# A change to a kernel

A Trainium2 kernel in raw Bass. Each change is traced through the code before it is run; then its result is given, and at the end why.

## The inputs

From the reference program:

~~~python
kernel_name = 'mk_xattn_ffn_d1_seqx_r4_db7af0'
~~~

The reference program's inputs, by name, type and shape:

~~~text
x: float32 [8, 256, 256]
ctx_1024: float32 [8, 77, 256]
itok_BxS_0_1023: int32 [8, 256]
itok_BxS2_0_2047: int32 [8, 77]
L0_xattn_q1_w: float32 [256, 256]
L0_xattn_q2_w: float32 [256, 256]
L0_xattn_kv1_w: float32 [512, 256]
L0_xattn_kv2_w: float32 [512, 256]
L0_xattn_proj_w: float32 [256, 256]
L0_xattn_proj_b: float32 [256]
L0_xattn_norm_w: float32 [256]
L0_xattn_lambda_1: float32 [1, 16, 1, 1]
L0_xattn_lambda_2: float32 [1, 16, 1, 1]
L0_ffn_gate_w: float32 [8, 256]
L0_ffn_gate_up_proj: float32 [8, 2048, 256]
L0_ffn_down_proj: float32 [8, 256, 1024]
~~~

## The kernel

This version passes the check below. Parts that the changes do not touch are left out, as marked.

~~~python
from contextlib import ExitStack
import numpy as np
import concourse.bass as bass
from concourse import mybir
F32 = mybir.dt.float32
BF16 = mybir.dt.bfloat16
F16 = mybir.dt.float16
I32 = mybir.dt.int32
U32 = mybir.dt.uint32
ALU = mybir.AluOpType
ACT = mybir.ActivationFunctionType
AX = mybir.AxisListType
P = 128
B, S, D = 8, 256, 256
SK = 77
H, HD = 16, 16
E, FF = 8, 1024
T = B * S
TT = T // P
TPB = S // P
KC = D // P
# ... lines 22 to 25 left out
NTP = NS * SUB
# ... lines 27 to 31 left out
KW = BG * SK
W1N, W2N = KC * 2 * FF, FC * D
EW = 2 * (W1N + W2N)
# ... lines 35 to 39 left out
LATE = [(n, half * CH // 2) for n in range(EARLY * NCH, E * NCH - 2) for half in range(2)]
# ... lines 41 to 43 left out
FILL = [FC * s + c for s, chunks in enumerate(((3, 4, 5, 6), (1, 3, 5, 6), (1, 3, 5, 6, 7), (1, 3, 5, 6, 7), (1, 2, 3, 5, 6, 7), (1, 2, 3, 5, 6, 7), (1, 2, 3, 4))) for c in chunks]
# ... lines 45 to 49 left out
def moe_attention_kernel(nc, x, ctxT, wqT, wkT, wvT, projT, proj_b, norm_w, lam1, lam2, gateT, w1, w2, out):
    ctx = ExitStack()
    with ctx:
        def sb(name, shape, dt):
            return ctx.enter_context(nc.sbuf_tensor(name, shape, dt))
        def sem(name):
            return ctx.enter_context(nc.semaphore(name))
# ... lines 57 to 75 left out
        big = carver(late, 3 * EW)
        att = carver(FB[:, :], 3072)
        setup = carver(tail, EW)
        qst = [big(H * S, BF16).rearrange("p (h q) -> p h q", h=H) for _ in range(2)]
        kst = [big(H * 2 * SK, BF16).rearrange("p (h n) -> p h n", h=H) for _ in range(2)]
        VWP = H * VW + 16
        vp = big(B * VWP).rearrange("p (b n) -> p b n", b=B)
        wq_sb = big(KC * 2 * D).rearrange("p (k n) -> p k n", k=KC)
        bias_bc = big(D)
        gate_sb = big(KC * E).rearrange("p (k n) -> p k n", k=KC)
        bn = big(TPB * 2 * 6).rearrange("p (w t n) -> p w t n", w=2, t=TPB)
        mv = big(TPB * 2 * 2).rearrange("p (w t n) -> p w t n", w=2, t=TPB)
        veps = big(TPB * 3).rearrange("p (w t) -> p w t", w=3)
        rstd = big(TPB * 3).rearrange("p (w t) -> p w t", w=3)
        big(36)
        x2 = big(TPB * D).rearrange("p (t n) -> p t n", t=TPB)
        xmid = big(TPB * D).rearrange("p (t n) -> p t n", t=TPB)
        x2s = big(TPB * 2 * D, BF16).rearrange("p (t s n) -> p t s n", t=TPB, s=2)
        ql = big(4 * S, BF16).rearrange("p (m n) -> p m n", m=4)
        pj_sb = big(KC * D).rearrange("p (k n) -> p k n", k=KC)
        ots = big(4 * 512).rearrange("p (g n) -> p g n", g=4)
        xa = big(TPB * D).rearrange("p (t n) -> p t n", t=TPB)
        xd = big(TPB * D).rearrange("p (t n) -> p t n", t=TPB)
        mT = big(S, BF16)
        o_ab = big(TPB * 2 * D).rearrange("p (t a n) -> p t a n", t=TPB, a=2)
        o_sb = o_ab[:, :, 0, :]
        mx = big(TPB * 2 * H).rearrange("p (t a h) -> p t a h", t=TPB, a=2)
        mneg = big(TPB * 2 * 2 * H, BF16).rearrange("p (t a s h) -> p t a s h", t=TPB, s=2, a=2)
# ... lines 104 to 113 stand in the diff
        ctx_sb = setup(KC * B * SK).rearrange("p (k n) -> p k n", k=KC)
        kh = [setup(4 * KW, BF16).rearrange("p (m n) -> p m n", m=4) for _ in range(2)]
        kl = [setup(4 * KW, BF16).rearrange("p (m n) -> p m n", m=4) for _ in range(2)]
        after = carver(tail, 2 * W1N)
        oT, x2T, sq_junk = after(KC * P), after(KC * P), after(D)
        split = [after(2 * CH, BF16).rearrange("p (s n) -> p s n", s=2) for _ in range(2)]
        r_rank = after(E)
        r_iota = after(P)
        r_tok = after(TT)
# ... lines 123 to 158 left out
        r_past, r_here, r_left = (rt(NS * E).rearrange("p (i e) -> p i e", e=E) for _ in range(3))
        r_last = rt(E)
        r_exf, r_lenf = rt(NS), rt(NS)
        ffb = carver(FB[:, :], 13312)
        xg = [ffb(2 * D, BF16) for _ in range(2)]
        xgT = [ffb(4 * CAP, BF16).rearrange("p (c n) -> p c n", c=4) for _ in range(2)]
        hid = [ffb(CAP) for _ in range(2)]
        hT = [ffb(2 * CAP, BF16).rearrange("p (s n) -> p s n", s=2) for _ in range(3)]
        yT = ffb(KC * CAP).rearrange("p (k n) -> p k n", k=KC)
# ... lines 168 to 173 stand in the diff
        r_idx = te(FB[:, 7424:7424 + 2 * TT * E].bitcast(U32))
        banks = ctx.enter_context(nc.psum_tensor("bank", [P, 8, 512], F32))
        bank = [banks[:, i, :] for i in range(8)]
        sc_bank, st_bank, v_bank, ot_bank = bank[0:2], bank[2:4], bank[4:6], bank[4]
        k_bank = [bank[0:4], [*bank[4:6], *bank[2:4]]]
        A5, A6, A7 = bank[5], bank[6], bank[7]
        up_bank, turn_bank = [bank[0:2], bank[2:4]], bank[7]
        first_bank = bank[6], bank[7], bank[5], bank[0]
        def turned_bank(n):
# ... lines 183 to 186 left out
        qd = [nc.dram_tensor(f"q_parts{p}", [2, QROWS, H, S], BF16, kind="Internal").ap() for p in range(2)]
        kd = [nc.dram_tensor(f"k_parts{n}", [2, 3 * HD, H, KW], BF16, kind="Internal").ap() for n in range(2)]
        xs = nc.dram_tensor("x_parts", [T + SUB * P, 2 * D], BF16, kind="Internal").ap()
# ... lines 190 to 193 left out
        wq_in = sem("wq_in")
# ... lines 195 to 203 left out
        v_mm = sem("v_mm")
        v_ready = sem("v_ready")
        zero_ready = sem("zero_ready")
        vp_ready = sem("vp_ready")
        pj_ready = sem("pj_ready")
        stack0_ready = sem("stack0_ready")
        stack1_ready = sem("stack1_ready")
        xa_in = sem("xa_in")
        x1_in = sem("x1_in")
        ln1_stats = sem("ln1_stats")
# ... lines 214 to 219 stand in the diff
        qh_ready = sem("qh_ready")
        ql_ready = sem("ql_ready")
        qd_out = sem("qd_out")
        sc_mm = sem("sc_mm")
        mx_ready = sem("mx_ready")
        mneg_ready = sem("mneg_ready")
        mt_mm = sem("mt_mm")
        mT_ready = sem("mT_ready")
        m_in = sem("m_in")
# ... lines 229 to 283 left out
        kst_in = [[sem(f"kst_in{p}{half}") for half in range(2)] for p in range(2)]
        qst_in = [[sem(f"qst_in{p}{half}") for half in range(2)] for p in range(2)]
# ... lines 286 to 291 left out
        late_hi = sem("late_hi")
        neg_ready = sem("neg_ready")
        diff_mm = sem("diff_mm")
        diff_ready = sem("diff_ready")
        late_lo = sem("late_lo")
        y_out = [sem(f"y_out{p}") for p in range(2)]
        xg_in = [sem(f"xg_in{p}") for p in range(2)]
        xg_first = [sem(f"xg_first{p}") for p in range(2)]
        block = ctx.enter_context(nc.Block())
# ... lines 301 to 326 stand in the diff
        PE_END = (("X2", Z), ("DT", Z + 2), ("DT", Z + 3), ("X2", Z + 1), ("LG", Z), ("OT", Z + 2), ("PJ", Z + 2), ("OT", Z + 3), ("LG", Z + 1),
                  ("PJ", Z + 3), ("X2", Z + 2), ("X2", Z + 3), ("LG", Z + 2), ("LG", Z + 3))
        ACT_END = (("C2", Z), ("XH", Z), ("XH", Z + 1), ("SQ", Z + 2), ("OC", Z + 2), ("C2", Z + 1), ("SQ", Z + 3), ("OC", Z + 3), ("C2", Z + 2),
                   ("XH", Z + 2), ("C2", Z + 3), ("XH", Z + 3))
        DVE_END = (("N2", Z + 1), ("XL", Z), ("DV", Z + 2), ("DV", Z + 3), ("LC", Z), ("P1", Z + 2), ("P2", Z + 2), ("LC", Z + 1), ("P1", Z + 3),
                   ("P2", Z + 3), ("XL", Z + 1), ("N2", Z + 2), ("N2", Z + 3), ("XL", Z + 2), ("LC", Z + 2), ("XL", Z + 3), ("LC", Z + 3))
        END_BANK = {("X2", Z + 1): 0, ("LG", Z): 1, ("PJ", Z + 3): 0, ("LG", Z + 1): 4, ("OT", Z + 3): 6, ("X2", Z + 2): 5, ("LG", Z + 2): 2,
                    ("X2", Z + 3): 6, ("LG", Z + 3): 1}
        def bank_no(kind, n):
            return END_BANK.get((kind, n), {"OT": 5, "PJ": 7, "X2": 7, "LG": 5}[kind])
        def steps(plan, end=None):
            rest = []
            for b in range(B + 3):
                for kind, i, ahead in plan:
                    if FIRST.get(kind, 0) <= b + ahead < B:
# ... lines 342 to 355 left out
        def score_group(g):
            u, t = g // 2, g % 2
            return t, range(3 * u, min(3 * u + 3, H))
# ... lines 359 to 381 left out
        def _(sp):
            def load_x(b):
                if b > 1:
                    sp.wait_ge(xn_ready, 2 * b if b > 2 else 2)
                sp.dma_start(xd if b == 1 else xa, x[b * S:(b + 1) * S, :].rearrange("(t p) n -> p t n", p=P)).then_inc(x1_in if b == 1 else xa_in, 16)
# ... lines 387 to 390 left out
            for k in range(KC):
                sp.dma_start(wq_sb[:, k, :], wqT[k * P:(k + 1) * P, :]).then_inc(wq_in, 16)
# ... lines 393 to 405 left out
            def load_late(j):
                n, at = LATE[j]
                if j < LSTG:
                    sp.wait_ge(pv_mm, H * B)
                elif j < LSTG + NU:
# ... lines 411 to 416 left out
            def stack_out(dst, r, parts, a, done):
                rows = dst[a, r * HD:(r + 1) * HD].rearrange("d (j half) n -> j d (half n)", half=2)
                src = parts[:, 2 * a:2 * a + 2, :].rearrange("p m n -> p (m n)")
                sp.dma_start(rows, src).then_inc(done, 16)
            def queries_out(b, a):
                if b >= 2:
                    for half in range(2):
                        sp.wait_ge(qst_in[b % 2][half], 32 * (b // 2))
# ... lines 425 to 430 left out
            def keys_in(b, half):
                heads = slice(half * H // 2, (half + 1) * H // 2)
                if b >= 2:
                    sp.wait_ge(st_mm, H * (b - 2) + (half + 1) * H // 2)
                for a in range(2):
                    n = b % BG * SK
                    sp.dma_start(kst[b % 2][64 * a:64 * a + 3 * HD, heads, a * SK:(a + 1) * SK],
                                 kd[b // BG][a, :, heads, n:n + SK]).then_inc(kst_in[b % 2][half], 16)
            def queries_in(b, half):
                heads = slice(half * H // 2, (half + 1) * H // 2)
                sp.wait_ge(qd_out, 96 * (b + 1))
                for a in range(2):
                    sp.dma_start(qst[b % 2][64 * a:64 * a + QROWS, heads, :], qd[b % 2][a, :, heads, :]).then_inc(qst_in[b % 2][half], 16)
            def shifts(b):
# ... lines 445 to 450 stand in the diff
                    sp.dma_start(qd[p][a, 3 * HD:QROWS, :, :].rearrange("r h q -> r (h q)"),
                                 qst[0][0:2].rearrange("p h q -> p (h q)")).then_inc(zq_out, 16)
            for n in range(STG):
                load_piece(n)
            def keys_out(n, a):
                sp.wait_ge(kh_ready, 4 * n + 2 * a + 2)
                stack_out(kd[n], 0, kh[n], a, kd_out[n])
                sp.wait_ge(kl_ready, 4 * n + 2 * a + 2)
                stack_out(kd[n], 1, kl[n], a, kd_out[n])
# ... lines 460 to 466 left out
            for a in range(2):
                rows = slice(64 * a, 64 * a + 2 * HD), slice(64 * a + 2 * HD, 64 * a + 3 * HD)
# ... lines 469 to 471 left out
            for half in range(2):
                queries_in(0, half)
# ... lines 474 to 481 left out
            for half in range(2):
                keys_in(1, half)
            for half in range(2):
                queries_in(1, half)
# ... lines 486 to 492 left out
                sp.dma_start(xs[T + i * P:T + (i + 1) * P, :], o_sb[:, 0, :].bitcast(BF16)).then_inc(pads_out, 16)
                sp.dma_start(out[T + i * P:T + (i + 1) * P, :], o_sb[:, 0, :]).then_inc(pads_out, 16)
            sp.wait_ge(kd_out[1], 16 * 6)
            for kind, i, b in steps(SP_PLAN):
                r = b * S + i * P
                if kind == "QI":
                    keys_in(b, i)
                    queries_in(b, i)
                if kind == "QOH":
# ... lines 502 to 507 stand in the diff
                    shifts(b)
                if kind == "XD":
                    sp.wait_ge(*((xm1_ready, TPB * b) if b > 0 else (xn_ready, 2 * TPB)))
                    sp.dma_start(xd, x[b * S:(b + 1) * S, :].rearrange("(t p) n -> p t n", p=P)).then_inc(xd_in, 16)
                if kind == "OO":
                    sp.wait_ge(xm_ready, TPB * b + i + 1)
                    sp.dma_start(out[r:r + P, :], xmid[:, i, :]).then_inc(xm_out[i], 16)
                if kind == "XD" and b == B - 1:
                    for j in range(LSTG):
                        load_late(j)
                if kind == "OX":
                    sp.wait_ge(x2l_ready, TPB * b + i + 1)
                    sp.dma_start(xs[r:r + P, :], x2s[:, i].rearrange("p s n -> p (s n)")).then_inc(x2_out[i], 16)
                if kind == "W" and piece_of(b, i) is not None and piece_of(b, i) >= SPLIT_FIRST + STG:
# ... lines 522 to 537 left out
            for s in range(NS - 1):
                for half in range(2):
                    for i in range(2):
                        turn_tile(s + 1, 2 * half + i)
                    if s == E - 2 and half == 1:
                        park_in()
                    for j in range(NU, len(LATE)):
                        if FC * s + (0, 3)[half] <= due[j] < FC * s + (3, FC)[half]:
                            load_late(j)
        @block.gpsimd
        def _(pool):
            pool_count = [0]
            def step(ins, n=pool_count):
                ins.then_inc(pool_step, 1)
# ... lines 552 to 557 left out
            def lo_part(n, quarter):
                hi, lo = parts(n)
                c = slice(quarter * CH // 4, (quarter + 1) * CH // 4)
                pool.wait_ge(w_hi, n + 1)
                nc.gpsimd.tensor_tensor(lo[:, c], stage[n % STG][:, c], hi[:, c], ALU.subtract).then_inc(w_lo, 1)
            def routing_constants():
# ... lines 564 to 575 left out
                for j, size in enumerate(CANDS):
# ... lines 577 to 592 left out
            pool.wait_ge(xn_ready, TPB)
# ... lines 594 to 596 left out
                pool.dma_start(normw[:, k:k + 1], norm_w[k * P:(k + 1) * P, :]).then_inc(smalls_in, 16)
            pool.dma_start(bias_bc, proj_b.partition_broadcast(P)).then_inc(smalls_in, 16)
            pool.dma_start(lams[:, 0, :], lam1.partition_broadcast(P)).then_inc(smalls_in, 16)
            pool.dma_start(lams[:, 1, :], lam2.partition_broadcast(P)).then_inc(smalls_in, 16)
            step(nc.gpsimd.memset(kst[1].rearrange("p h n -> p (h n)").bitcast(F32), 0.0))
            nc.gpsimd.memset(kst[1][32:64, :, 0:SK], 1.0).then_inc(stack1_ready, 1)
            nc.gpsimd.memset(kst[1][96:128, :, SK:2 * SK], 1.0).then_inc(stack1_ready, 1)
            pool.wait_ge(stack1_ready, 3)
            ln1(1)
            ln1(2)
# ... lines 607 to 618 stand in the diff
                if kind == "R2":
                    add_epsilon(1, i, mv[:, 1, i, 1:2], ln2_stats, TPB * b + i, 1.0, 1e-5, ln2_var)
                    inverse_root(1, i, ln2_var, TPB * b + i, ln2_rstd)
                if kind == "L" and piece_of(b, i // 4) is not None:
                    lo_part(piece_of(b, i // 4), i % 4)
            for i in range(TPB):
                pool.wait_ge(xm_out[i], 16 * B)
                pool.wait_ge(x2_out[i], 16 * B)
            pool.wait_ge(route_a, 1)
            step(nc.gpsimd.tensor_scalar(r_sum, r_exp, 1.0, None, ALU.add))
# ... lines 629 to 631 left out
            nc.gpsimd.tensor_tensor(r_wl, r_w, r_wh, ALU.subtract).then_inc(parts_ready, 1)
# ... lines 633 to 668 left out
        def _(act):
            def hi_part(n):
                act.wait_ge(stage_in[n % STG], 16 * (n // STG + 1))
                if n == EARLY * NCH:
                    act.wait_ge(v_ready, B)
                    keys_written(act)
                nc.scalar.activation(parts(n)[0], stage[n % STG], ACT.Copy).then_inc(w_hi, 1)
            def xnT_copy(b):
                act.wait_ge(xt_mm, b + 1)
# ... lines 678 to 683 stand in the diff
                    act.wait_ge(qd_out, 96 * b)
                nc.scalar.activation(qh[:, 2 * a:2 * a + 2, :].rearrange("p m n -> p (m n)"), (A6, A7)[a][:, :], ACT.Copy).then_inc(qh_ready, 1)
            def mt_copy(b):
# ... lines 687 to 693 stand in the diff
                if n >= 8:
                    act.wait_ge(pv_mm, 4 * (n // 4 - 1))
                nc.scalar.activation(pr[n % 8][0:SK, :], st_bank[h % 2][0:SK, :], ACT.Exp).then_inc(p_ready, 1)
            def ots_copy(b, g):
                act.wait_ge(pv_mm, H * b + 4 * g + 4)
                if TPB * b > 0:
                    act.wait_ge(dt_mm, TPB * b)
                nc.scalar.activation(ots[:, g, :], ot_bank[:, :], ACT.Copy).then_inc(ots_ready, 1)
            def square(n, i):
# ... lines 703 to 706 left out
            def oT_copy(n):
# ... lines 708 to 710 left out
                nc.scalar.activation(oT, bank[bank_no("OT", n)][:, 0:KC * P], ACT.Copy).then_inc(oT_ready, 1)
            def x2_hi(b, i):
# ... lines 713 to 715 left out
                nc.scalar.activation(x2s[:, i, 0, :], x2[:, i, :], ACT.Copy).then_inc(x2h_ready, 1)
            def x2T_copy(n):
# ... lines 718 to 720 left out
                elif n > 0:
                    act.wait_ge(lg_mm, n)
                nc.scalar.activation(x2T_of(n), bank[bank_no("X2", n)][:, 0:KC * P], ACT.Copy).then_inc(x2T_ready, 1)
            def keys_hi(n, m):
                act.wait_ge(kv_mm, 4 * n + m + 1)
                nc.scalar.activation(kh[n][:, m, :], k_bank[n][m][:, 0:KW], ACT.Copy, scale=SCALE).then_inc(kh_ready, 1)
            def values(b):
# ... lines 728 to 730 left out
                v = vp[0:SK, b, 0:H * VW].rearrange("p (h d) -> p h d", h=H)[:, :, 0:HD]
                nc.scalar.activation(v, v_bank[b % 2][0:SK, 0:D].rearrange("p (h d) -> p h d", h=H), ACT.Copy).then_inc(v_ready, 1)
            xnT_copy(0)
            for m in range(4):
                keys_hi(0, m)
            for a in range(2):
                q_hi(0, a)
            for m in range(4):
                keys_hi(1, m)
            xnT_copy(1)
            values(0)
            values(1)
            q_hi(1, 0)
# ... lines 744 to 749 stand in the diff
            values(4)
            values(5)
            mt_copy(0)
            act.wait_ge(mT_ready, 1)
            for a in range(2):
                act.dma_start(qst[0][64 * a + 48:64 * a + 50, :, :], mT[2 * H * a:2 * H * (a + 1), :]).then_inc(m_in, 16)
            values(6)
            values(7)
            q_hi(2, 0)
            q_hi(2, 1)
            exp(0, 0)
            def late_hi_part(j):
                act.wait_ge(late_in[j % LSTG], 16 * (j // LSTG + 1))
                nc.scalar.activation(late_parts(j)[0], late_stage[j % LSTG], ACT.Copy).then_inc(late_hi, 1)
            def difference(j):
                act.wait_ge(diff_mm, j + 1)
                nc.scalar.activation(late_parts(j)[1], bank[(3, 4)[j % 2]][:, :], ACT.Copy).then_inc(diff_ready, 1)
            keys_written(act)
            for kind, i, b in steps(ACT_PLAN, ACT_END):
                n = TPB * b + i
                if kind == "E":
                    exp(b, i)
                    if b == 0 and i in (2, 4):
# ... lines 773 to 780 stand in the diff
                    mt_copy(b)
                if kind == "SQ":
                    square(n, i)
                if kind == "OC":
                    oT_copy(n)
                if kind == "XH":
                    x2_hi(b, i)
                if kind == "C2":
                    x2T_copy(n)
                if kind == "H" and piece_of(b, i) is not None:
                    hi_part(piece_of(b, i))
            def xgT_copy(i):
                act.wait_ge(xgt_mm, i + 1)
                nc.scalar.activation(xgT[0][:, :, i * P:(i + 1) * P], first_bank[i][:, 0:2 * P].bitcast(BF16).rearrange("p (c n) -> p c n", c=4),
                                     ACT.Copy).then_inc(xgT_by_act, 1)
# ... lines 796 to 813 left out
            def hidden_hi(k):
# ... lines 815 to 817 left out
                nc.scalar.activation(hT[k % 3][:, 0, :], hid[k % 2], ACT.Copy).then_inc(hi_ready, 1)
            def yT_copy(s, kc):
# ... lines 820 to 822 left out
                nc.scalar.activation(yT[:, kc, :], y_bank(s, kc)[:, :], ACT.Copy).then_inc(yT_ready[kc], 1)
# ... lines 824 to 837 left out
        def _(dve):
            count = [0]
            def step(ins):
                count[0] += 1
                ins.then_inc(dve_step, 1)
                dve.wait_ge(dve_step, count[0])
            def x_of(b):
                return xd if b == 1 else xa
            def ln1_stats_of(b):
                dve.wait_ge(*((x1_in, 16) if b == 1 else (xa_in, 16 * max(b, 1))))
                for t in range(TPB):
                    if b > 0:
                        dve.wait_ge(xn_ready, TPB * b)
                    step(nc.vector.bn_stats(bn[:, 0, t, :], x_of(b)[:, t, :]))
                    nc.vector.bn_aggr(mv[:, 0, t, :], bn[:, 0, t, :]).then_inc(ln1_stats, 1)
# ... lines 853 to 859 stand in the diff
            for n in range(3):
                nc.vector.memset(bank[n][:, (462, 462, 308)[n]:512], 0.0).then_inc(bank_ready, 1)
            ln1_stats_of(0)
            ln1_norm(0)
            nc.vector.memset(qst[0].rearrange("p h q -> p (h q)").bitcast(F32), 0.0).then_inc(stack0_ready, 1)
            nc.vector.memset(o_sb[:, 0, :], 0.0).then_inc(zero_ready, 1)
            def keys_lo(n, m):
                dve.wait_ge(kh_ready, 4 * n + m + 1)
                nc.vector.scalar_tensor_tensor(out=kl[n][:, m, :], in0=k_bank[n][m][:, 0:KW], scalar=SCALE, in1=kh[n][:, m, :],
                                               op0=ALU.mult, op1=ALU.subtract).then_inc(kl_ready, 1)
# ... lines 870 to 875 left out
            nc.vector.memset(vp[:, :, 0:H * VW].rearrange("p b (h d) -> p b h d", h=H)[:, :, :, HD], 1.0).then_inc(vp_ready, 1)
            nc.vector.memset(vp[:, :, H * VW:VWP], 1.0).then_inc(vp_ready, 1)
            keys_lo(0, 3)
            ln1_stats_of(1)
            def q_lo(b, a):
                dve.wait_ge(qh_ready, 2 * b + a + 1)
                m = slice(2 * a, 2 * a + 2)
                nc.vector.tensor_tensor(ql[:, m, :].rearrange("p m n -> p (m n)"), (A6, A7)[a][:, :], qh[:, m, :].rearrange("p m n -> p (m n)"),
                                        ALU.subtract).then_inc(ql_ready, 1)
# ... lines 885 to 890 left out
            def negate(b):
# ... lines 892 to 897 left out
                nc.vector.scalar_tensor_tensor(out=lo, in0=src, scalar=-1.0, in1=hi,
                                               op0=ALU.mult, op1=ALU.subtract).then_inc(mneg_ready, 1)
# ... lines 900 to 915 left out
            step(nc.vector.tensor_tensor(lams[:, 2, :], lams[:, 1, :], lams[:, 0, :], ALU.subtract))
# ... lines 917 to 919 left out
            for kind, i, b in steps(DVE_PLAN, DVE_END):
                n = TPB * b + i
                if kind == "LS":
                    ln1_stats_of(b)
                if kind == "LN":
                    ln1_norm(b)
                if kind == "QL":
                    q_lo(b, i)
                if kind == "MX":
                    maxima(b, i)
                if kind == "NEG":
                    negate(b)
                if kind == "DV":
# ... lines 933 to 936 left out
                    u = u.rearrange("p a (h d) -> p a h d", h=H)
# ... lines 938 to 941 left out
                    step(nc.vector.tensor_tensor(o_ab[:, i].rearrange("p a (h d) -> p a h d", h=H), u[:, :, :, 0:HD],
                                                 rc.unsqueeze(3).broadcast_to([P, 2, H, HD]), ALU.mult))
                    nc.vector.tensor_tensor(o_sb[:, i, :], o_ab[:, i, 0, :], o_ab[:, i, 1, :], ALU.add).then_inc(o_ready, 1)
                if kind == "P1":
# ... lines 946 to 950 left out
                    nc.vector.scalar_tensor_tensor(out=xmid[:, i, :], in0=bank[bank_no("PJ", n)][:, 0:D], scalar=rstd[:, 2, i:i + 1], in1=xd[:, i, :],
                                                   op0=ALU.mult, op1=ALU.add).then_inc(xm1_ready, 1)
                if kind == "P2":
# ... lines 954 to 958 left out
                if kind == "N2":
# ... lines 960 to 963 left out
                    nc.vector.tensor_scalar(x2[:, i, :], xmid[:, i, :], mv[:, 1, i, 0:1], rstd[:, 1, i:i + 1],
                                            ALU.subtract, ALU.mult).then_inc(x2_ready, 1)
                if kind == "XL":
                    dve.wait_ge(x2h_ready, n + 1)
                    nc.vector.tensor_tensor(x2s[:, i, 1, :], x2[:, i, :], x2s[:, i, 0, :], ALU.subtract).then_inc(x2l_ready, 1)
                if kind == "LC":
                    if n == TT - 5:
# ... lines 971 to 976 left out
                        for c in range(2):
                            g = slice(c * TT // JL, (c + 1) * TT // JL)
                            nc.vector.tensor_copy(r_toks[:, g, :], r_tok.rearrange("p (g j) -> p g j", j=JL))
                    dve.wait_ge(lg_mm, n + 1)
                    token_logits = bank[bank_no("LG", n)][:, 0:E]
# ... lines 982 to 991 left out
            nc.vector.tensor_tensor(r_diff, r_max[:, :, 1], r_max[:, :, 0], ALU.subtract).then_inc(route_d, 1)
# ... lines 993 to 1011 left out
            step(nc.vector.tensor_tensor(r_start, r_end, r_nt, ALU.subtract))
# ... lines 1013 to 1026 left out
            for q in range(RG):
                G = 2 * TT // JL // RG
                g = slice(q * G, (q + 1) * G)
# ... lines 1030 to 1039 left out
            for q in range(RG):
                g = slice(q * G, (q + 1) * G)
# ... lines 1042 to 1049 left out
            step(nc.vector.tensor_tensor(r_here, r_here, r_past, ALU.subtract))
# ... lines 1051 to 1053 left out
            step(nc.vector.tensor_tensor(r_left, every(r_last), r_left, ALU.subtract))
# ... lines 1055 to 1068 left out
            def hidden_lo(k):
                dve.wait_ge(hi_ready, k + 1)
                nc.vector.tensor_tensor(hT[k % 3][:, 1, :], hid[k % 2], hT[k % 3][:, 0, :], ALU.subtract).then_inc(lo_ready, 1)
# ... lines 1072 to 1076 left out
            def result(c):
# ... lines 1078 to 1080 left out
                elif c >= LAST + 2:
                    dve.wait_ge(y_out[c % 2], 16 * (c // 2 - 1))
                elif c >= 2:
                    dve.wait_ge(y_out[c % 2], 16 * (c // 2))
                turned = turned_bank(c // 2)[:, c % 2 * D:(c % 2 + 1) * D]
                nc.vector.tensor_scalar(result_tile(c), turned, slot_w[:, c:c + 1], None, ALU.mult).then_inc(y_ready, 1)
            def late_lo_part(j):
                dve.wait_ge(late_hi, j + 1)
                hi, lo = late_parts(j)
                nc.vector.tensor_tensor(lo, late_stage[j % LSTG], hi, ALU.subtract).then_inc(late_lo, 1)
# ... lines 1091 to 1111 left out
        def _(pe):
            taken = {n: None for n in range(8)}
            def bank_for(n, sem_name, value):
                if taken[n]:
                    pe.wait_ge(*taken[n])
                taken[n] = (sem_name, value)
                return bank[n]
            pe.wait_ge(const_ready, 1)
            def transposed_x(b):
                pe.wait_ge(xn_ready, TPB * (b + 1))
                A = bank_for(6, xnT_ready, b + 1)
                for k in range(KC):
                    for t in range(TPB):
# ... lines 1125 to 1135 stand in the diff
                ins.then_inc(q_mm, 1)
            def scores_for_max(b, g):
                t, heads = score_group(g)
                if g == 0:
                    pe.wait_ge(kl_ready, 4)
                if g % 4 == 0 and g < 8:
                    pe.wait_ge(qst_in[b % 2][g // 4], 32 * (b // 2 + 1))
                    keys = 32 * (b // 2 + 1) if b % 2 else 32 * (b // 2) + 64 * (g == 0)
                    if keys > 0:
                        pe.wait_ge(kst_in[b % 2][g // 4], keys)
                if 12 * b + g - 1 > 0:
                    pe.wait_ge(mx_ready, 12 * b + g - 1)
                for n, h in enumerate(heads):
                    ins = nc.tensor.matmul(sc_bank[g % 2][:, 2 * SK * n:2 * SK * (n + 1)], qst[b % 2][:, h, t * P:(t + 1) * P], kst[b % 2][:, h, :],
                                           start=True, stop=True)
# ... lines 1151 to 1157 stand in the diff
            def scores(b, h):
                n = H * b + h
                if h == 0:
                    pe.wait_ge(m_in, 32 * (b + 1))
                    pe.wait_ge(kl_ready, 8)
                if n - 1 > 0:
                    pe.wait_ge(p_ready, n - 1)
                for a in range(2):
                    ins = nc.tensor.matmul(st_bank[h % 2][0:SK, a * S:(a + 1) * S], kst[b % 2][:, h, a * SK:(a + 1) * SK], qst[b % 2][:, h, :],
                                           start=True, stop=True)
                ins.then_inc(st_mm, 1)
# ... lines 1169 to 1180 left out
            def heads_to_tokens(n, i):
                pe.wait_ge(ots_ready, 4 * (n // TPB) + 4)
                for a in range(2):
                    A = bank_for((2 if n == TT - 1 else 5) + a, o_ready, n + 1)
                    for g in range(4):
                        c = a * S + i * P
                        ins = nc.tensor.transpose(A[:, g * P:(g + 1) * P], ots[:, g, c:c + P], identf[:, :])
                ins.then_inc(dt_mm, 1)
            def turned(src, src_sem, n, done, bank_no, taken_by):
                pe.wait_ge(src_sem, n + 1)
                A = bank_for(bank_no, taken_by, n + 1)
                for k in range(KC):
                    ins = nc.tensor.transpose(A[:, k * P:(k + 1) * P], src[:, k * P:(k + 1) * P], identf[:, :])
                ins.then_inc(done, 1)
            def product(src, src_sem, n, weights, width, done, bank_no, taken_by):
                pe.wait_ge(src_sem, n + 1)
                A = bank_for(bank_no, taken_by, n + 1)
                for k in range(KC):
                    ins = nc.tensor.matmul(A[:, 0:width], src[:, k * P:(k + 1) * P], weights[:, k, :], start=(k == 0), stop=(k == KC - 1))
                ins.then_inc(done, 1)
# ... lines 1201 to 1204 left out
            def keys(n):
                for m in range(4):
                    if n == 1 and m >= 2:
                        pe.wait_ge(kl_ready, m + 1)
                    for k in range(KC):
                        ins = nc.tensor.matmul(k_bank[n][m][:, 0:KW], wk_sb[:, k, m * P:(m + 1) * P], ctx_sb[:, k, n * KW:(n + 1) * KW],
                                               start=(k == 0), stop=(k == KC - 1))
                    ins.then_inc(kv_mm, 1)
            def values(b):
# ... lines 1214 to 1219 left out
                for k in range(KC):
                    ins = nc.tensor.matmul(v_bank[b % 2][0:SK, 0:D], ctx_sb[:, k, b * SK:(b + 1) * SK], wv_sb[:, k, :],
                                           start=(k == 0), stop=(k == KC - 1))
                ins.then_inc(v_mm, 1)
# ... lines 1224 to 1265 left out
                    to = bank[(3, 4)[j % 2]][:, :]
                    nc.tensor.matmul(to, identf[:, :], late_stage[j % LSTG], start=True, stop=False)
                    nc.tensor.matmul(to, nident, late_parts(j)[0], start=False, stop=True).then_inc(diff_mm, 1)
                unit[0] += n
            for kind, i, b in steps(PE_PLAN, PE_END):
                n = TPB * b + i
                if (kind, n) == PE_END[0]:
                    taken.update({0: (mx_ready, 12 * B), 1: (mx_ready, 12 * B), 2: (p_ready, H * B), 3: (p_ready, H * B), 4: (ots_ready, 4 * B)})
                if kind == "S":
# ... lines 1275 to 1282 stand in the diff
                    scores_for_max(b, i)
                if kind == "MT":
                    transposed_max(b)
                if kind == "DT":
                    heads_to_tokens(n, i)
                if kind == "OT":
                    turned(o_sb[:, i, :], o_ready, n, otr_mm, bank_no(kind, n), oT_ready)
                if kind == "PJ":
                    product(oT, oT_ready, n, pj_sb, D, pj_mm, bank_no(kind, n), xm1_ready)
                if kind == "X2":
                    turned(x2[:, i, :], x2_ready, n, x2t_mm, bank_no(kind, n), x2T_ready)
                if kind == "LG":
# ... lines 1295 to 1309 left out
            for j in range(2 * TT):
# ... lines 1311 to 1315 left out
                ins = nc.tensor.matmul(bank[2][:, 0:NTP], oneh[:, g, :, o], rtab[:, g, 0, :, o], start=(j == 0), stop=(j == 2 * TT - 1))
            ins.then_inc(route_mm, 1)
            differences(UNITS[3])
            for j in range(2 * TT):
# ... lines 1320 to 1322 left out
                ins = nc.tensor.matmul(bank[1][:, 0:2 * NTP], oneh[:, g, :, o], rtab[:, g, 1:3, :, o].rearrange("p k n -> p (k n)"),
                                       start=(j == 0), stop=(j == 2 * TT - 1))
            ins.then_inc(route_mm, 1)
            wf = WE[:, :, :].rearrange("p e n -> p (e n)")
            def turned_rows(i):
                pe.wait_ge((xg_in if i < 2 else xg_first)[i % 2], 16)
                A = first_bank[i][:, 0:2 * P].bitcast(BF16)
                for c in range(4):
                    ins = nc.tensor.transpose(A[:, c * P:(c + 1) * P], gathered(i)[:, c * P:(c + 1) * P], ident[:, :])
                ins.then_inc(xgt_mm, 1)
            def up(s, c, at):
# ... lines 1334 to 1347 left out
                terms = [(kc, wpart, part) for kc in range(KC) for wpart, part in ((0, 0), (0, 1), (1, 0))]
                for gu in range(2):
                    to = up_bank[k % 2][gu][:, :].shape_from_register(long[s % 2])
                    for z, (kc, wpart, part) in enumerate(terms):
                        o = wpart * W1N + kc * 2 * FF + gu * FF + c * P
                        ins = nc.tensor.matmul(to, wf[:, bass.ds(at + o, P)], xgT[s % 2][:, 2 * part + kc, :].shape_from_register(long[s % 2]),
                                               start=(z == 0), stop=(z == len(terms) - 1))
                ins.then_inc(g_mm, 1)
            def down(s, c, at):
# ... lines 1357 to 1360 left out
                for kc in range(KC):
# ... lines 1362 to 1365 left out
                    for wpart, part in ((0, 0), (0, 1), (1, 0)):
                        o = 2 * W1N + wpart * W2N + c * D + kc * P
                        first = c == 0 and wpart == 0 and part == 0
                        last = c == FC - 1 and wpart == 1
                        ins = nc.tensor.matmul(to, wf[:, bass.ds(at + o, P)], hT[k % 3][:, part, :].shape_from_register(long[s % 2]),
                                               start=first, stop=last, skip_group_check=True)
                ins.then_inc(d_mm, 1)
            def turned_result(s, half):
                for kc in range(KC):
                    pe.wait_ge(yT_ready[kc], s + 1)
                if 0 < 2 * s + half < 2 * NS - 1:
                    pe.wait_ge(y_ready, 2 * (2 * s + half))
                for i in range(2):
                    r = (2 * half + i) * P
                    for kc in range(KC):
                        ins = nc.tensor.transpose(turned_bank(2 * s + half)[:, i * D + kc * P:i * D + (kc + 1) * P], yT[:, kc, r:r + P], identf[:, :])
                ins.then_inc(yt_mm, 1)
# ... lines 1383 to 1393 left out
            for s in range(NS):
                for c in range(FC):
# ... lines 1396 to 1398 left out
                    elif s > 0:
# ... lines 1400 to 1410 left out
_SHAPES = {"x": (T, D), "ctxT": (D, B * SK), "wqT": (D, 2 * D), "wkT": (D, 2 * D), "wvT": (D, D), "projT": (D, D),
           "proj_b": (D,), "norm_w": (D, 1), "lam1": (H,), "lam2": (H,), "gateT": (D, E), "w1": (E, P, W1N), "w2": (E, P, W2N)}
def kernel(**inputs):
# ... lines 1414 to 1418 left out
    def by_half(w1, w2):
        return np.stack([w1, w2]).reshape(2, H // 2, 2, HD, D).transpose(4, 0, 2, 1, 3).reshape(D, 2 * D)
    arrays = {
        "x": a["x"].reshape(T, D),
        "ctxT": a["ctx_1024"].reshape(B * SK, D).T,
        "wqT": by_half(a["L0_xattn_q1_w"], a["L0_xattn_q2_w"]),
        "wkT": by_half(kv1[:D], kv2[:D]),
        "wvT": kv1[D:].T,
        "projT": a["L0_xattn_proj_w"].T,
        "proj_b": a["L0_xattn_proj_b"],
        "norm_w": a["L0_xattn_norm_w"].reshape(D, 1),
        "lam1": a["L0_xattn_lambda_1"].reshape(H),
        "lam2": a["L0_xattn_lambda_2"].reshape(H),
        "gateT": a["L0_ffn_gate_w"].T,
        "w1": a["L0_ffn_gate_up_proj"].transpose(0, 2, 1).reshape(E, KC, P, 2 * FF).transpose(0, 2, 1, 3).reshape(E, P, W1N),
        "w2": a["L0_ffn_down_proj"].transpose(0, 2, 1).reshape(E, FC, P, D).transpose(0, 2, 1, 3).reshape(E, P, W2N),
# ... lines 1435 to 1437 left out
    out = nc.dram_tensor("out", (T + SUB * P, D), F32, kind="ExternalOutput").ap()
    moe_attention_kernel(nc, *args, out)
    r = _run(nc, [{k: cont(v) for k, v in arrays.items()}], core_ids=[0])
    return r.results[0]["out"][:T].reshape(B, S, D)
~~~

## The check

Each version is built for the chip and then run in the instruction-level simulator with its race detector on. The run must end, and the outputs must be finite and agree with the reference within bounds. A version can fail by a data race, a semaphore race, a deadlock, NaN or inf, wrong values, a read of memory that it has not written, or a refusal by the build. The simulator fills memory that was never written with NaN and refuses most reads of bytes that still belong to an earlier tile.

## Change 1, to the kernel above

~~~diff
--- before.py
+++ after.py
@@ -104,10 +104,12 @@
         sumsq = big(TPB)
         rc = big(2 * H).rearrange("p (a h) -> p a h", a=2)
         lams = big(3 * H).rearrange("p (a h) -> p a h", a=3)
+        wqs = big(2 * KC * 2 * D, BF16).rearrange("p (s n) -> p s n", s=2)
         normw = big(KC)
         negh = big(2)
         xn = att(TPB * D).rearrange("p (t n) -> p t n", t=TPB)
         xnT = att(KC * S).rearrange("p (k n) -> p k n", k=KC)
+        xnT_parts = xnT.rearrange("p k n -> p (k n)").bitcast(BF16).rearrange("p (c n) -> p c n", c=2 * KC)
         qh = att(4 * S, BF16).rearrange("p (m n) -> p m n", m=4)
         wk_sb = setup(KC * 2 * D).rearrange("p (k n) -> p k n", k=KC)
         wv_sb = setup(KC * D).rearrange("p (k n) -> p k n", k=KC)
@@ -168,6 +170,7 @@
         y_sb = [ffb(D) for _ in range(2)]
         spare = carver(FB[:, 7680:13312], 5632)
         pr = [tail[:, 2 * W1N + 1024 * n:2 * W1N + 1024 * (n + 1)].bitcast(F32) for n in range(4)] + [spare(512) for _ in range(4)]
+        xns = spare(TPB * 2 * D, BF16).rearrange("p (t s n) -> p t s n", t=TPB, s=2)
         late_stage = [tail[:, 2 * W1N + CH * n:2 * W1N + CH * (n + 1)].bitcast(F32) for n in range(LSTG)]
         stage = [FB[:, 3072 + 2 * CH * n:3072 + 2 * CH * (n + 1)].bitcast(F32) for n in range(STG)]
         r_max = te(FB[:, 7168:7168 + 2 * TT * E].bitcast(F32))
@@ -214,6 +217,11 @@
         ln1_var = sem("ln1_var")
         ln1_rstd = sem("ln1_rstd")
         xn_ready = sem("xn_ready")
+        xnh_ready = sem("xnh_ready")
+        xnl_ready = sem("xnl_ready")
+        xn_turned = [sem(f"xn_turned{t}") for t in range(TPB)]
+        wqh_ready = sem("wqh_ready")
+        wql_ready = sem("wql_ready")
         xt_mm = sem("xt_mm")
         xnT_ready = sem("xnT_ready")
         q_mm = sem("q_mm")
@@ -301,26 +309,26 @@
         PE_PLAN = (
             ("DT", 0, -1), ("S", 2, 0), ("SC", 2, 1), ("S", 3, 0), ("X2", 0, -2), ("SC", 3, 1), ("S", 4, 0), ("S", 5, 0), ("PV", 0, 0),
             ("OT", 0, -1), ("S", 6, 0), ("S", 7, 0), ("SC", 4, 1), ("SC", 5, 1), ("DT", 1, -1), ("PJ", 0, -1), ("SC", 6, 1), ("S", 8, 0),
-            ("S", 9, 0), ("SC", 7, 1), ("PV", 1, 0), ("XT", 0, 3), ("LG", 0, -2), ("SC", 8, 1), ("SC", 9, 1), ("X2", 1, -2), ("S", 10, 0),
-            ("S", 11, 0), ("SC", 10, 1), ("Q", 0, 3), ("SC", 11, 1), ("OT", 1, -1), ("S", 12, 0), ("PV", 2, 0), ("S", 13, 0), ("PJ", 1, -1),
+            ("S", 9, 0), ("SC", 7, 1), ("PV", 1, 0), ("LG", 0, -2), ("SC", 8, 1), ("SC", 9, 1), ("X2", 1, -2), ("S", 10, 0),
+            ("S", 11, 0), ("SC", 10, 1), ("SC", 11, 1), ("OT", 1, -1), ("S", 12, 0), ("PV", 2, 0), ("S", 13, 0), ("Q", 0, 3), ("PJ", 1, -1),
             ("MT", 0, 1), ("S", 14, 0), ("S", 15, 0), ("LG", 1, -2), ("Q", 1, 3), ("PV", 3, 0), ("SC", 0, 2), ("S", 0, 1), ("S", 1, 1), ("SC", 1, 2))
         ACT_PLAN = (
-            ("E", 1, 0), ("E", 2, 0), ("E", 3, 0), ("C2", 0, -2), ("XH", 0, -2), ("E", 4, 0), ("E", 5, 0), ("OC", 0, -1), ("E", 6, 0), ("E", 7, 0),
-            ("SQ", 0, -1), ("OS", 0, 0), ("H", 2, 0), ("E", 8, 0), ("E", 9, 0), ("OS", 1, 0), ("XC", 0, 3), ("H", 0, 1), ("XH", 1, -2), ("E", 10, 0),
-            ("E", 11, 0), ("SQ", 1, -1), ("C2", 1, -2), ("QH", 0, 3), ("OC", 1, -1), ("E", 12, 0), ("E", 13, 0), ("OS", 2, 0), ("MC", 0, 1),
+            ("E", 1, 0), ("E", 2, 0), ("E", 3, 0), ("NH", 0, 3), ("C2", 0, -2), ("XH", 0, -2), ("E", 4, 0), ("E", 5, 0), ("OC", 0, -1), ("E", 6, 0), ("E", 7, 0),
+            ("SQ", 0, -1), ("OS", 0, 0), ("H", 2, 0), ("E", 8, 0), ("E", 9, 0), ("OS", 1, 0), ("H", 0, 1), ("XH", 1, -2), ("E", 10, 0),
+            ("E", 11, 0), ("SQ", 1, -1), ("C2", 1, -2), ("OC", 1, -1), ("E", 12, 0), ("E", 13, 0), ("OS", 2, 0), ("QH", 0, 3), ("MC", 0, 1),
             ("E", 14, 0), ("E", 15, 0), ("H", 1, 1), ("QH", 1, 3), ("OS", 3, 0), ("E", 0, 1))
         DVE_PLAN = (
-            ("QL", 1, 2), ("MX", 0, 1), ("MX", 1, 1), ("DV", 0, -1), ("MX", 2, 1), ("MX", 3, 1), ("N2", 1, -2), ("LN", 0, 3), ("MX", 4, 1),
+            ("QL", 1, 2), ("MX", 0, 1), ("MX", 1, 1), ("LN", 0, 3), ("DV", 0, -1), ("MX", 2, 1), ("MX", 3, 1), ("N2", 1, -2), ("MX", 4, 1),
             ("MX", 5, 1), ("DV", 1, -1), ("MX", 6, 1), ("MX", 7, 1), ("P1", 0, -1), ("LC", 0, -2), ("MX", 8, 1), ("MX", 9, 1), ("MX", 10, 1),
-            ("P2", 0, -1), ("MX", 11, 1), ("NEG", 0, 1), ("QL", 0, 3), ("XL", 0, -2), ("XL", 1, -2), ("P1", 1, -1), ("N2", 0, -1), ("P2", 1, -1),
+            ("P2", 0, -1), ("MX", 11, 1), ("NEG", 0, 1), ("XL", 0, -2), ("XL", 1, -2), ("QL", 0, 3), ("P1", 1, -1), ("N2", 0, -1), ("P2", 1, -1),
             ("LC", 1, -2), ("LS", 0, 4))
         POOL_PLAN = (
             ("L", 9, -1), ("L", 10, -1), ("L", 11, -1), ("L", 0, 0), ("RM", 1, -2), ("L", 1, 0), ("L", 2, 0), ("R2", 0, -2), ("R2", 1, -2),
-            ("L", 3, 0), ("RS", 0, 3), ("L", 4, 0), ("L", 5, 0), ("L", 6, 0), ("L", 7, 0), ("RS", 1, 3), ("RM", 0, -1), ("L", 8, 0))
+            ("L", 3, 0), ("RS", 0, 3), ("RS", 1, 3), ("L", 4, 0), ("L", 5, 0), ("L", 6, 0), ("NL", 0, 3), ("L", 7, 0), ("RM", 0, -1), ("L", 8, 0))
         SP_PLAN = (
-            ("QI", 1, 1), ("OX", 0, -3), ("OX", 1, -3), ("W", 2, 0), ("QOH", 0, 2), ("OO", 0, -2), ("XD", 0, -1), ("QOL", 0, 2), ("W", 0, 1),
+            ("QI", 1, 1), ("OX", 0, -3), ("OX", 1, -3), ("W", 2, 0), ("QOH", 0, 2), ("OO", 0, -2), ("XD", 0, -1), ("QOL", 0, 2), ("W", 0, 1), ("NT", 0, 3),
             ("OO", 1, -2), ("QOH", 1, 2), ("QOL", 1, 2), ("XA", 0, 4), ("W", 1, 1), ("QI", 0, 2), ("SH", 0, 1))
-        FIRST = {"XT": 3, "XC": 3, "Q": 3, "QH": 3, "QL": 2, "QOH": 2, "QOL": 2, "QI": 2, "LS": 4, "RS": 4, "LN": 4, "XA": 4, "SC": 1,
+        FIRST = {"NH": 3, "NL": 3, "NT": 3, "Q": 3, "QH": 3, "QL": 2, "QOH": 2, "QOL": 2, "QI": 2, "LS": 4, "RS": 4, "LN": 4, "XA": 4, "SC": 1,
                  "MX": 1, "W": 0}
         SPLIT_FIRST = 2
         Z = TT - 4
@@ -445,6 +453,11 @@
                 sp.wait_ge(mT_ready, b + 1)
                 for a in range(2):
                     sp.dma_start(qst[b % 2][64 * a + 48:64 * a + 50, :, :], mT[2 * H * a:2 * H * (a + 1), :]).then_inc(m_in, 16)
+            def turned_norm(b):
+                for t in range(TPB):
+                    sp.wait_ge(xnl_ready, TPB * (b - 3) + t + 1)
+                    sp.wait_ge(q_mm, 2 * b)
+                    sp.dma_start(xnT_parts[:, :, t * P:(t + 1) * P], xns[:, t].rearrange("p s (k f) -> p (s k) f", k=KC), transpose=True).then_inc(xn_turned[t], 16)
             sp.wait_ge(stack0_ready, 1)
             for p in range(2):
                 for a in range(2):
@@ -502,6 +515,8 @@
                     queries_out(b, i)
                 if kind == "QOL":
                     queries_lo_out(b, i)
+                if kind == "NT":
+                    turned_norm(b)
                 if kind == "XA":
                     load_x(b)
                 if kind == "SH":
@@ -607,12 +622,22 @@
             for n in range(SPLIT_FIRST):
                 for quarter in range(4):
                     lo_part(n, quarter)
+            for k in range(KC):
+                for c in range(2):
+                    pool.wait_ge(wqh_ready, 1)
+                    part = slice(c * D, (c + 1) * D)
+                    whole = slice((2 * k + c) * D, (2 * k + c + 1) * D)
+                    nc.gpsimd.tensor_tensor(wqs[:, 1, whole], wq_sb[:, k, part], wqs[:, 0, whole], ALU.subtract).then_inc(wql_ready, 1)
             ln1(3)
             routing_constants()
             for kind, i, b in steps(POOL_PLAN):
                 if kind == "RS":
                     add_epsilon(0, i, mv[:, 0, i, 1:2], ln1_stats, TPB * b + i, 1.0, 1e-5, ln1_var)
                     inverse_root(0, i, ln1_var, TPB * b + i, ln1_rstd)
+                if kind == "NL":
+                    for t in range(TPB):
+                        pool.wait_ge(xnh_ready, b - 2)
+                        nc.gpsimd.tensor_tensor(xns[:, t, 1, :], xn[:, t, :], xns[:, t, 0, :], ALU.subtract).then_inc(xnl_ready, 1)
                 if kind == "RM":
                     add_epsilon(2, i, sumsq[:, i:i + 1], ss_ready, TPB * b + i, 1.0 / D, 1e-6, rms_var)
                     inverse_root(2, i, rms_var, TPB * b + i, rms_ready)
@@ -678,6 +703,12 @@
                 if 2 * b > 0:
                     act.wait_ge(q_mm, 2 * b)
                 nc.scalar.activation(xnT.rearrange("p k n -> p (k n)"), A6[:, :], ACT.Copy).then_inc(xnT_ready, 1)
+            def xn_hi(b):
+                act.wait_ge(xn_ready, TPB * (b + 1))
+                if b > 3:
+                    for t in range(TPB):
+                        act.wait_ge(xn_turned[t], 16 * (b - 3))
+                nc.scalar.activation(xns[:, :, 0, :], xn, ACT.Copy).then_inc(xnh_ready, 1)
             def q_hi(b, a):
                 act.wait_ge(q_mm, 2 * b + a + 1)
                 if 96 * b > 0:
@@ -687,7 +718,7 @@
                 act.wait_ge(mt_mm, b + 1)
                 if 32 * b > 0:
                     act.wait_ge(m_in, 32 * b)
-                nc.scalar.activation(mT[0:64, :], A6[0:64, 0:S // 2].bitcast(BF16), ACT.Copy).then_inc(mT_ready, 1)
+                nc.scalar.activation(mT[0:64, :], A5[0:64, 0:S // 2].bitcast(BF16), ACT.Copy).then_inc(mT_ready, 1)
             def exp(b, h):
                 n = b * H + h
                 act.wait_ge(st_mm, n + 1)
@@ -744,6 +775,8 @@
             q_hi(1, 1)
             values(2)
             values(3)
+            act.wait_ge(wq_in, 16 * KC)
+            nc.scalar.activation(wqs[:, 0, :], wq_sb.rearrange("p k n -> p (k n)"), ACT.Copy).then_inc(wqh_ready, 1)
             hi_part(0)
             hi_part(1)
             xnT_copy(2)
@@ -773,8 +806,8 @@
                         hi_part(SPLIT_FIRST + i // 2 - 1)
                 if kind == "OS":
                     ots_copy(b, i)
-                if kind == "XC":
-                    xnT_copy(b)
+                if kind == "NH":
+                    xn_hi(b)
                 if kind == "QH":
                     q_hi(b, i)
                 if kind == "MC":
@@ -853,7 +886,9 @@
             def ln1_norm(b):
                 for t in range(TPB):
                     dve.wait_ge(ln1_rstd, TPB * b + t + 1)
-                    if b > 0:
+                    if b > 3:
+                        dve.wait_ge(xnl_ready, TPB * (b - 3))
+                    elif b > 0:
                         dve.wait_ge(xt_mm, b)
                     nc.vector.tensor_scalar(xn[:, t, :], x_of(b)[:, t, :], mv[:, 0, t, 0:1], rstd[:, 0, t:t + 1],
                                             ALU.subtract, ALU.mult).then_inc(xn_ready, 1)
@@ -1125,11 +1160,22 @@
                         ins = nc.tensor.transpose(A[:, k * S + t * P:k * S + (t + 1) * P], xn[:, t, k * P:(k + 1) * P], identf[:, :])
                 ins.then_inc(xt_mm, 1)
             def queries(b, a):
-                pe.wait_ge(wq_in, 16 * KC)
-                pe.wait_ge(xnT_ready, b + 1)
+                if b < 3:
+                    pe.wait_ge(wq_in, 16 * KC)
+                    pe.wait_ge(xnT_ready, b + 1)
+                else:
+                    pe.wait_ge(wql_ready, 4)
+                    for t in range(TPB):
+                        pe.wait_ge(xn_turned[t], 16 * (b - 2))
                 A = bank_for(6 + a, ql_ready, 2 * b + a + 1)
+                terms = [(k, wpart, part) for k in range(KC) for wpart, part in ((0, 0), (0, 1), (1, 0))]
                 for half in range(2):
                     m = 2 * a + half
+                    if b >= 3:
+                        for z, (k, wpart, part) in enumerate(terms):
+                            ins = nc.tensor.matmul(A[:, half * S:(half + 1) * S], wqs[:, wpart, (4 * k + m) * P:(4 * k + m + 1) * P],
+                                                   xnT_parts[:, KC * part + k, :], start=(z == 0), stop=(z == len(terms) - 1))
+                        continue
                     for k in range(KC):
                         ins = nc.tensor.matmul(A[:, half * S:(half + 1) * S], wq_sb[:, k, m * P:(m + 1) * P], xnT[:, k, :],
                                                start=(k == 0), stop=(k == KC - 1))
@@ -1151,7 +1197,7 @@
                 ins.then_inc(sc_mm, 1)
             def transposed_max(b):
                 pe.wait_ge(mneg_ready, b + 1)
-                A = bank_for(6, mT_ready, b + 1)
+                A = bank_for(5, mT_ready, b + 1)
                 for t in range(TPB):
                     ins = nc.tensor.transpose(A[0:64, t * 64:(t + 1) * 64].bitcast(BF16), mneg[:, t].rearrange("p a s h -> p (a s h)"), ident[:, :])
                 ins.then_inc(mt_mm, 1)
@@ -1275,8 +1321,6 @@
                     scores(b, i)
                 if kind == "PV":
                     weighted_values(b, i)
-                if kind == "XT":
-                    transposed_x(b)
                 if kind == "Q":
                     queries(b, i)
                 if kind == "SC":
~~~

### Trace

1. The hunks in order:
 - Buffers: `wqs` (2048 bf16) is carved from `big` before `normw` and `negh`. `xnT_parts` is a bf16 view of `xnT`. `xns` (1024 bf16) comes from `spare`.
 - Semaphores: `xnh_ready`, `xnl_ready`, `xn_turned[0..1]`, `wqh_ready`, `wql_ready`.
 - Plans: XT and XC go; NH (ACT), NL (Pool) and NT (SP) come. LN, RS, Q, QH and QL move.
 - SP: `turned_norm`, a transposing DMA `xns` -> `xnT_parts`.
 - Pool: low parts of `wq` and of `xn`.
 - ACT: `xn_hi`, the high part of `wq`, and `mt_copy` reads `A5` instead of `A6`.
 - DVE: for b > 3 `ln1_norm` waits on `xnl_ready`.
 - PE: `queries` for b >= 3 uses twelve bf16 matmuls over two halves; `transposed_max` takes bank 5 instead of 6.

2. Space in `big`, in bf16 elements, taking VW = 17 (16 values and the column of ones at `HD`): 8192 + 4928 + 4608 + 2048 + 512 + 32 + 48 + 16 + 12 + 12 + 72 = 20480. Then x2 1024, xmid 1024, x2s 1024, ql 1024, pj 1024, ots 4096, xa 1024, xd 1024, mT 256, o_ab 2048, mx 128, mneg 128, sumsq 4, rc 64, lams 96 give 34468. With `wqs` 2048, `normw` 4 and `negh` 4 the total is 36524 elements, 73048 bytes, against 3 * EW = 36864 elements, 73728 bytes. It fits. `spare` holds 4 * 1024 + 1024 = 5120 of 5632.

3. Are the indices of the split weights right? `whole` starts at (2k + c) * 256 = 512k + 256c, which matches `wq_sb` flattened as `(k n)`. The matmul reads (4k + m) * 128 = 512k + 128m. The last slice, k=1 and m=3, ends at 1024. ACT waits `wq_in` 32, Pool waits `wqh_ready` 1, PE waits `wql_ready` 4, and four increments exist. Every byte has a writer.

4. Does the transpose give the right blocks? The source `xns[:, t]` as `p (s k) f` is [128, 4, 128]. The destination is [128, 4, 128] at columns t * 128. Block c = 2s + k, and PE reads `KC * part + k`, the same numbering. It is 2-byte data, issued from SP, with SBUF as destination; the Trainium skill's transpose constraints (page "DMA: Bandwidth & Descriptors") are met. Both transposes are issued from SP, so they are one stream. Whether the builder takes a 3-D transpose view is not settled by a printed line.

5. Reuse of `xnT`: b=3 waits `q_mm` 6, so queries(0..2) have finished reading. b=7 waits 14. The fp32 writer `xnT_copy` ends at b=2. Closed by `sp.wait_ge(q_mm, 2 * b)`.

6. Reuse of `xns` and `xn`: at b=3, NH waits `xn_ready` 8, NL waits `xnh_ready` 1, and NT waits `xnl_ready` 1 and then 2. At b=4, LN waits `xnl_ready` 2 and NH waits `xn_turned` 16. At b=7 those are 8 and 64. One DMA at a time is in flight on each `xn_turned[t]`, since NH of b+1 waits for its full count before NL and NT of b+1 can follow. The later `yT` and `y_sb` cover those bytes only after PE has consumed queries(7).

7. Can the new order deadlock? Loop b, batch b+3: LN needs both RS, now adjacent in Pool and preceded by R2(1,-2), which needs P2 of DVE loop b-1. NH needs LN, and NL needs NH. L4..L6 need H(1) of ACT loop b-1. SP's `W(0,1)` stands before NT and may wait for L7, which follows NL, but NL depends only on the NT of loop b-1. Q(0,3) needs NT. QH(0,3) needs `qd_out` of batch b+2, sent by QOH/QOL(1,2) after NT; QL(1,2) is DVE's first item. MT stands after Q(0,3) on PE and MC after QH(0,3) on ACT, so those agree. No cycle appears.

8. Banks in the steady loop. Bank 6: DT(0), DT(1), Q(0,3). Bank 7 takes Q(1,3) after PJ(1). Bank 5: DT(0), OT(0), DT(1), LG(0), OT(1), MT, LG(1). Each goes through `bank_for`; MT waits for `oT_ready` of OC(1), which stands before E12 on ACT, and LG(1) waits for `mT_ready` from MC, which stands before E14. This closes inside the loop.

9. What about the prologue, where `transposed_max(0)` also moves to bank 5? `v_bank` is `bank[4:6]`, so `v_bank[b % 2]` for odd b is bank 5: values(1), (3), (5), (7) go there. The ACT prologue order is `values(4)`, `values(5)`, `mt_copy(0)`, the wait on `mT_ready`, `values(6)`, `values(7)`. So `mt_copy(0)` falls between two value copies that use the same bank.
 PE writes values with `nc.tensor.matmul(v_bank[b % 2][0:SK, 0:D], ...)`, not through a tile returned by `bank_for`. Bank 5, partitions 0..76, columns 0..255, overlaps the max transpose at partitions 0..63, columns 0..127.

10. Which waits could keep them apart? The MT(0) write needs ACT's copy of values(5), meaning `v_ready` 6. `transposed_max` waits `mneg_ready` 1 and `taken[5]`. `mneg_ready` comes from DVE after scores and maxima, a chain through `q_hi(0)` and `qst`, not through ACT's values(5). The printed `values` code records nothing in `taken[5]`.
 For values(7), the two-bank rotation needs `v_ready` 6 only. ACT reaches that count before `mt_copy(0)`, so such a wait does not cover the read of `A5`. The opposite order, PE values(7) before MT(0), is worse: ACT copies values(7) after `mt_copy(0)`, so MT would overwrite values not yet read.
 The waits in `values` and the PE prologue order are left out. Safety would need `v_ready` 6 before MT(0) and `mT_ready` 1 before values(7). With MT in bank 6 neither was needed, and the diff adds neither.

11. Does hardware ordering help? TensorE's own writes land in issue order, but the hazard is between PE writes and ACT reads. The Trainium skill's PSUM page says that TensorE and ScalarE on one bank and quadrant at once raise a collision, and that the hardware does not arbitrate. Partitions 0..63 are shared, so nothing else separates them.

12. Remaining: the bf16 split drops low-times-low, about the error already accepted in the `qh`/`ql` scheme, so values should hold. The new DMA and split chain closes by the waits of steps 5 and 6.

13. Weighing: the steady loop is sound. The exposed place is bank 5 in the prologue, shared by values(5), MT(0) and values(7) without a printed wait between PE and ACT. The forecast is a data race on PSUM bank 5, found by the race detector before wrong values are compared. The doubt lies in the unprinted waits of `values` and the prologue order.

Verdict before the run: it fails with a data race (chance of passing: 32 in 100).

### Result

The version failed with a data race.

~~~text
PsumBankConflict: PSUM bank conflict (core 0): PE WRITE(bank) and the earlier Activation READ(bank) both use PSUM bank 5, partitions 0-31, and nothing orders them: the earlier instruction is Activation instruction #24 and engine PE is only synchronized with Activation instructions through #18.
Prior Instruction I-1810 : ACT Activation wait:S[v_mm]>=6 out=[dt.float32@WE_set+32576:[[49152, 77], [17, 16], [1, 16]]] in=[dt.float32@bank_set+2560:[[4096, 77], [1, 256]], 0, 1, 0] func=ActivationFunctionType.Copy  update:S[v_ready]++1
Current Instruction I-5408 :  PE Matmult wait:S[mneg_ready]>=1 out=[dt.bfloat16@bank_set+5120:[[8192, 64], [1, 128]]] in=[dt.bfloat16@identf_set+1:[[256, 128], [2, 128]], dt.bfloat16@WE_set+83328:[[98304, 128], [1, 64]]] start_tensor_calc=True stop_tensor_calc=True is_transpose=True tile_size=(128, 64) tile_position=(0, 0) 
~~~

## Trying a fix

Steps 9 and 10 found it: the PE transpose, I-5408, writes bank 5 after only `mneg_ready` 1, while I-1810, Activation #24, is the `values(5)` read. MT(0) needs `v_ready` 6; values(7) needs `mT_ready` 1 against the same slip.

~~~diff
--- before.py
+++ after.py
@@ -1198,4 +1198,6 @@
             def transposed_max(b):
                 pe.wait_ge(mneg_ready, b + 1)
+                if b == 0:
+                    pe.wait_ge(v_ready, 6)
                 A = bank_for(5, mT_ready, b + 1)
                 for t in range(TPB):
@@ -1258,4 +1260,6 @@
                     ins.then_inc(kv_mm, 1)
             def values(b):
+                if b == 7:
+                    pe.wait_ge(mT_ready, 1)
                 if b == 0:
                     pe.wait_ge(wv_in, 16 * KC)
~~~

`v_ready` 6 orders the `values(5)` read before MT(0), and `mT_ready` 1 orders `mt_copy(0)` before values(7) refills bank 5. The second wait deadlocks if values(7) precedes MT(0) on PE; synchronization only through #18, the copy of values(3), makes that unlikely. In the loop, `p_ready` covers the copy of values(7) before MT(1). The transposing DMA of batch 3 had not been reached, so a hidden fault there is the main doubt. Chance of passing: 77 in 100.

The patched version passed the check.

The run confirms that both waits together pass the check, so neither leaves PE waiting for ever; it was not run on a chip. The `v_ready` 6 wait cures the reported pair by ordering it. The `mT_ready` 1 wait guards the other place, values(7), but no run tested that hunk alone, and its need rests on left-out lines of `values` and of PE's prologue. MT(0) stays in bank 5; it can no longer overlap the `values(5)` copy, nor values(7) `mt_copy(0)`.

## Why change 1 failed

Two engines that use one PSUM bank and quadrant need an order between them, by a semaphore wait or a chain of them: the message reports that nothing orders the pair, and the Trainium skill's PSUM page supports the rule, since the hardware does not arbitrate. Before the change MT used bank 6, which the values never use and whose printed users in the prologue and the loop go through `bank_for`; that guards only what `taken` records. A chip is exposed too, to a collision or to an overwrite before the read; whether the timing meets is not run.

The trace in hindsight. The forecast was right. Steps 9 and 10 decided it: they name bank 5, `values(5)` and MT(0), and the missing `v_ready` 6. Step 10 rested partly on left-out lines, the waits in `values` and PE's prologue order. The failing run settles that PE had not synchronized with the `values(5)` copy. The second hazard named, the write of `values(7)` against the read of `mt_copy(0)`, was not reported; the patched version adds a wait for it. That PE got past that wait shows that MT(0) precedes values(7) there, so the opposite order of step 10 does not occur. The doubt in step 4, whether the builder takes the transpose view, is resolved already by the failing version, which was built before it ran; the deadlock check in step 7 is borne out by the patched version, in the simulator only.

To carry over. When a change moves a PSUM use to another bank, list every user of the new bank in the prologue as well as the loop, including those that bypass `bank_for`, and find the wait, or the chain of waits, that orders the last reader before the moved write, and the moved reader before the next write.
